# Limiting how many row-scatter DMAs the GpSimd queue keeps in flight in the routing phase

A Trainium2 kernel in raw Bass, reviewed for correctness before it was run.

## The reference

~~~python
import numpy as np
import jax
import jax.numpy as jnp
def _softmax(x, axis=-1):
    return jax.nn.softmax(x, axis=axis)
def _gelu(x):
    return jax.nn.gelu(x, approximate=True)
def _silu(x):
    return jax.nn.silu(x)
def _sigmoid(x):
    return jax.nn.sigmoid(x)
def _layernorm(x, axis=-1, eps=1e-05):
    m = jnp.mean(x, axis=axis, keepdims=True)
    v = jnp.var(x, axis=axis, keepdims=True)
    return (x - m) / jnp.sqrt(v + eps)
def _scatter_add(tgt, idx, src, axis=0):
    return tgt.at[idx].add(src)
def _segment_sum(src, seg, n):
    return jax.ops.segment_sum(src, seg, n)
kernel_name = 'mk_adaln_ffn_d1_seqx_r8_98e348'
def setup_inputs(seed: int=0):
    np.random.seed(seed)
    _w = jnp.asarray
    def _rec_inputs():
        import jax
        import jax.numpy as jnp
        _rk = jax.random.key(seed)
        x = -7.109e-05 + 0.9999 * jax.random.normal(jax.random.fold_in(_rk, 1), (128, 32, 256), jnp.float32)
        _lenS = 32 - jax.random.randint(jax.random.fold_in(_rk, 7), (128,), 0, max(1, 32 // 4) + 1, jnp.int32)
        _lenS2 = 32 - jax.random.randint(jax.random.fold_in(_rk, 8), (128,), 0, max(1, 32 // 4) + 1, jnp.int32)
        itok_B_1_198 = jax.random.randint(jax.random.fold_in(_rk, 11), (128,), 1, 199, jnp.int32)
        return (x, itok_B_1_198)
    x, itok_B_1_198 = _rec_inputs()
    def _L0_cond_setup():
        import jax, jax.numpy as jnp
        import numpy as np
        B, C, T = (128, 32, 256)
        S, D = (200, 32)
        key = jax.random.key(seed)
        k1, k2, k3 = jax.random.split(key, 3)
        x = jax.random.normal(k1, (B, C, T), dtype=jnp.float32)
        conditions = jax.random.randint(k2, (B,), 0, S, dtype=jnp.int64)
        weights = jax.random.normal(k3, (S, C, D), dtype=jnp.float32) / jnp.sqrt(jnp.float32(C))
        return {'x': x, 'conditions': conditions, 'weights': weights}
    _L0_cond_all = _L0_cond_setup()
    _L0_cond_in = {k: v for k, v in _L0_cond_all.items() if k in ('weights',)}
    del _L0_cond_all
    def _L0_ffn_setup():
        import jax, jax.numpy as jnp
        import numpy as np
        H, LAT, INTER, E, G, TOPK_G, TOP_K = (256, 128, 128, 32, 4, 2, 8)
        SHARED_INTER = 512
        ROUTED_SCALE = 2.5
        B, S = (2, 128)
        def relu2(x):
            return jnp.square(jax.nn.relu(x))
        key = jax.random.key(seed)
        ks = jax.random.split(key, 9)
        w = 0.02
        return {'hidden_states': jax.random.normal(ks[0], (B, S, H), jnp.float32), 'gate_w': jax.random.normal(ks[1], (E, H), jnp.float32) * w, 'gate_bias': jax.random.normal(ks[2], (E,), jnp.float32) * w, 'fc1_w': jax.random.normal(ks[3], (LAT, H), jnp.float32) * w, 'fc2_w': jax.random.normal(ks[4], (H, LAT), jnp.float32) * w, 'w1': jax.random.normal(ks[5], (E, INTER, LAT), jnp.float32) * w, 'w2': jax.random.normal(ks[6], (E, LAT, INTER), jnp.float32) * w, 'shared_up_w': jax.random.normal(ks[7], (SHARED_INTER, H), jnp.float32) * w, 'shared_down_w': jax.random.normal(ks[8], (H, SHARED_INTER), jnp.float32) * w}
    _L0_ffn_all = _L0_ffn_setup()
    _L0_ffn_in = {k: v for k, v in _L0_ffn_all.items() if k in ('gate_w', 'gate_bias', 'fc1_w', 'fc2_w', 'w1', 'w2', 'shared_up_w', 'shared_down_w')}
    del _L0_ffn_all
    return {'x': x, 'itok_B_1_198': itok_B_1_198, 'L0_cond_weights': _L0_cond_in['weights'], 'L0_ffn_gate_w': _L0_ffn_in['gate_w'], 'L0_ffn_gate_bias': _L0_ffn_in['gate_bias'], 'L0_ffn_fc1_w': _L0_ffn_in['fc1_w'], 'L0_ffn_fc2_w': _L0_ffn_in['fc2_w'], 'L0_ffn_w1': _L0_ffn_in['w1'], 'L0_ffn_w2': _L0_ffn_in['w2'], 'L0_ffn_shared_up_w': _L0_ffn_in['shared_up_w'], 'L0_ffn_shared_down_w': _L0_ffn_in['shared_down_w']}
def reference(x, itok_B_1_198, L0_cond_weights, L0_ffn_gate_w, L0_ffn_gate_bias, L0_ffn_fc1_w, L0_ffn_fc2_w, L0_ffn_w1, L0_ffn_w2, L0_ffn_shared_up_w, L0_ffn_shared_down_w):
    import jax
    import jax.numpy as jnp
    def _L0_cond_ref(x, conditions, weights):
        import jax, jax.numpy as jnp
        import numpy as np
        B, C, T = (128, 32, 256)
        S, D = (200, 32)
        w = weights[conditions]
        return jnp.einsum('bct,bcd->bdt', x, w)
    def _L0_ffn_ref(hidden_states, gate_w, gate_bias, fc1_w, fc2_w, w1, w2, shared_up_w, shared_down_w):
        import jax, jax.numpy as jnp
        import numpy as np
        H, LAT, INTER, E, G, TOPK_G, TOP_K = (256, 128, 128, 32, 4, 2, 8)
        SHARED_INTER = 512
        ROUTED_SCALE = 2.5
        B, S = (2, 128)
        def relu2(x):
            return jnp.square(jax.nn.relu(x))
        orig_shape = hidden_states.shape
        x = hidden_states.reshape(-1, H)
        T = x.shape[0]
        logits = jnp.einsum('th,eh->te', x.astype(jnp.float32), gate_w)
        scores = jax.nn.sigmoid(logits)
        sb = scores + gate_bias
        grp = sb.reshape(T, G, E // G)
        group_scores = jax.lax.top_k(grp, 2)[0].sum(-1)
        _, gidx = jax.lax.top_k(group_scores, TOPK_G)
        gmask = jax.nn.one_hot(gidx, G, dtype=sb.dtype).sum(1)
        masked = jnp.where(gmask[:, :, None] > 0, grp, -jnp.inf).reshape(T, E)
        _, topi = jax.lax.top_k(masked, TOP_K)
        wsel = jnp.take_along_axis(scores, topi, axis=1)
        wsel = wsel / wsel.sum(-1, keepdims=True) * ROUTED_SCALE
        cw = jnp.zeros((T, E), jnp.float32).at[jnp.arange(T)[:, None], topi].add(wsel)
        x_lat = x @ fc1_w.T
        h = relu2(jnp.einsum('tl,eil->eti', x_lat, w1))
        h = h * cw.T[:, :, None]
        y_lat = jnp.einsum('eti,eli->tl', h, w2)
        routed = y_lat @ fc2_w.T
        shared = relu2(x @ shared_up_w.T) @ shared_down_w.T
        return (shared + routed).reshape(orig_shape)
    x = x + _L0_ffn_ref(_L0_cond_ref(x, itok_B_1_198, L0_cond_weights), L0_ffn_gate_w, L0_ffn_gate_bias, L0_ffn_fc1_w, L0_ffn_fc2_w, L0_ffn_w1, L0_ffn_w2, L0_ffn_shared_up_w, L0_ffn_shared_down_w)
    return x
_drawn_inputs = setup_inputs
def setup_inputs(seed=0):
    import zlib
    import numpy as np
    out = dict(_drawn_inputs(seed))
    spreads = {}
    factors = {'L0_ffn_gate_w': 8.0,
     'L0_ffn_gate_bias': 8.0,
     'L0_ffn_fc1_w': 8.0,
     'L0_ffn_fc2_w': 8.0,
     'L0_ffn_w1': 8.0,
     'L0_ffn_w2': 8.0,
     'L0_ffn_shared_up_w': 8.0,
     'L0_ffn_shared_down_w': 8.0}
    for name, (base, spread) in spreads.items():
        noise = np.random.default_rng([zlib.crc32(name.encode()), seed]).standard_normal(out[name].shape)
        drawn = base * np.exp(spread * noise) if base else spread * noise
        out[name] = jnp.asarray(drawn.astype(out[name].dtype))
    for name, factor in factors.items():
        out[name] = (out[name] * factor).astype(out[name].dtype)
    return out
~~~

## The kernel before

This version passed the check below.

Parts that the change does not touch are left out, as marked.

~~~python
from contextlib import ExitStack
import concourse.bass as bass
from concourse import mybir
B, C, H = 128, 32, 256
EXPERTS, LAT, INTER = 32, 128, 128
GROUPS, TOP_GROUPS, TOP_K = 4, 2, 8
GROUP_SIZE = EXPERTS // GROUPS
SHARED = 512
ROUTED_SCALE = 2.5
P = 128
TOKENS = B * C
BANK = 512
BT = BANK // P
BLOCKS = TOKENS // BANK
TILES = TOKENS // P
BATCH_TILE = P // C
HALVES = H // P
UNIT = 2 * BANK
SHARED_CHUNKS = SHARED // P
SHARED_UNITS = BLOCKS * 2
X_RING = 7
XC_RING = 4
SID_RING = 8
S_RING = 4
BATCHES = BLOCKS // 2
NB = 2 * BT
SLOTS = TOKENS * TOP_GROUPS
X_TILES = SLOTS // BANK + GROUPS - 1
REGION = TOKENS + BANK
DUMMY = GROUPS * REGION
ROWS = DUMMY + BANK
PER_GROUP = GROUP_SIZE + 1
ROW = LAT + GROUPS * PER_GROUP
PAIRS = GROUP_SIZE // 2
SHIFT = float(1 << 20)
BIG = 1e38
TAKEN = -3e38
TINY = 1e-30
WARM_UP = 80
DMA = 16
UP0 = 0
DOWN0 = UP0 + HALVES * SHARED
GF = LAT + EXPERTS
GF0 = DOWN0 + SHARED_CHUNKS * H
FC2_0 = GF0 + HALVES * GF
SMALL = FC2_0 + H
REST = SMALL - GF0
K0 = 0
TRI0 = K0 + GROUPS * BLOCKS
TILE0 = TRI0 + GROUPS * GROUPS
FIRST0 = TILE0 + X_TILES * GROUPS
REGION0 = FIRST0 + X_TILES
TABLE_CONSTS = REGION0 + GROUPS
T_ROW, T_GROUP, T_COL, T_NEED = (n * X_TILES for n in range(4))
T_PAD = 4 * X_TILES
TABLE = T_PAD + GROUPS
def adaln_ffn(nc, x, cond, cond_w, gate_b, ids, pad_rows, region, table_consts, up_w, down_w, rest_w, experts_raw, out):
    f32, f32r, i32 = mybir.dt.float32, mybir.dt.float32r, mybir.dt.int32
    ALU, ACT, AX = mybir.AluOpType, mybir.ActivationFunctionType, mybir.AxisListType
    x_rows = x.rearrange("b c h -> (b c) h").rearrange("(n p) h -> p n h", p=P)
    out_rows = out[0:TOKENS, :].rearrange("(n p) h -> p n h", p=P)
    cond_dram = nc.dram_tensor("cond_dram", (B, C, C), f32).ap()
    rows_dram = nc.dram_tensor("rows_dram", (ROWS, ROW), f32).ap()
    w_dram = nc.dram_tensor("w_dram", (GROUPS, P, PAIRS, 2, 2, 2 * P), f32).ap()
    s_dram = nc.dram_tensor("s_dram", (S_RING, PER_GROUP, BANK), f32).ap()
    with ExitStack() as ctx:
        def sb(name, shape, dt=f32):
            return ctx.enter_context(nc.sbuf_tensor(name, shape, dt))
        def sem(name):
            return ctx.enter_context(nc.semaphore(name))
        def sems(name, n):
            return [sem(f"{name}{i}") for i in range(n)]
        x_in = sb("x_in", [P, X_RING, BT, H])
        cond_bd = sb("cond_bd", [P, TILES, P])
        scale_ring = cond_bd[:, :, :].rearrange("q n d -> q (n d)").rearrange("q (u t) -> q u t", u=PAIRS)
        cond_sb = sb("cond_sb", [P, 1], i32)
        xc_hi = sb("xc_hi", [P, XC_RING, HALVES, BANK], f32r)
        xc_lo = sb("xc_lo", [P, XC_RING, HALVES, BANK], f32r)
        small_hi = sb("small_hi", [P, SMALL], f32r)
        small_lo = sb("small_lo", [P, SMALL], f32r)
        w_ring = sb("w_ring", [P, 2, PAIRS, 2, 2, 2 * P], f32r)
        scaled = sb("scaled", [P, 2, UNIT])
        act_full = sb("act_full", [P, 2, UNIT])
        act_hi = sb("act_hi", [P, 2, UNIT], f32r)
        act_lo = sb("act_lo", [P, 2, UNIT], f32r)
        rows_sb = sb("rows_sb", [P, 2, BT, LAT])
        sid_sb = sb("sid_sb", [P, SID_RING, BT, PER_GROUP], i32)
        s_t = sb("s_t", [P, 2, BANK])
        x_hi, x_lo = (t[:, 0, :, :] for t in (xc_hi, xc_lo))
        y_hi, y_lo = (t[:, 1, 0, :] for t in (xc_hi, xc_lo))
        res = sb("res", [P, 2, UNIT])
        payload = sb("payload", [P, BATCHES, NB, ROW])
        ident = sb("ident", [P, P])
        tri = sb("tri", [P, P])
        ones = sb("ones", [P, P])
        bias_sb = sb("bias_sb", [P, EXPERTS])
        ids_sb = sb("ids_sb", [P, TILES], i32)
        region_sb = sb("region_sb", [P, GROUPS])
        consts_sb = sb("consts_sb", [1, TABLE_CONSTS])
        zero = sb("zero", [P, 1])
        table_load = sb("table_load", [P, 1])
        before = sb("before", [P, GROUPS, GROUPS])
        scores = sb("scores", [P, 2, NB, EXPERTS])
        biased, work, masked, left = (
            rows_sb[:, n // 2, 2 * (n % 2):2 * (n % 2) + 2, :].rearrange("q j l -> q (j l)")
            .rearrange("q (n e) -> q n e", e=EXPERTS) for n in range(4))
        cw, root, nonzero = (s_t[:, n // 2, (n % 2) * NB * EXPERTS:(n % 2 + 1) * NB * EXPERTS]
                             .rearrange("q (n e) -> q n e", e=EXPERTS) for n in range(3))
        top8 = sb("top8", [P, NB, 8])
        first, count, second, group_score, rank_at, low, high = (
            sb(n, [P, NB, GROUPS])
            for n in ("first", "count", "second", "group_score", "rank_at", "low", "high"))
        group_gt, group_eq = (sb(n, [P, NB, GROUPS, GROUPS]) for n in ("group_gt", "group_eq"))
        total = sb("total", [P, NB])
        chosen = sb("chosen", [P, BATCHES, NB, GROUPS])
        so_far = sb("so_far", [P, BATCHES, GROUPS])
        batch_sum = sb("batch_sum", [P, GROUPS])
        at = sb("at", [P, 2, NB])
        slot_idx = sb("slot_idx", [P, BATCHES, 2, NB], i32)
        counts = sb("counts", [1, GROUPS])
        t_gt = sb("t_gt", [1, GROUPS, BLOCKS])
        t_n = sb("t_n", [1, GROUPS])
        t_tri = sb("t_tri", [1, GROUPS, GROUPS])
        t_end = sb("t_end", [1, GROUPS])
        t_skip = sb("t_skip", [1, GROUPS])
        t_past = sb("t_past", [1, X_TILES, GROUPS])
        t_jump = sb("t_jump", [1, X_TILES, GROUPS])
        t_group = sb("t_group", [1, X_TILES])
        t_row = sb("t_row", [1, X_TILES])
        table = sb("table", [1, TABLE], i32)
        raw_up = scaled[:, 0, :]
        raw_down = scaled[:, 1, :]
        raw_rest = act_full[:, 0, 0:REST]
        raw_experts = res[:, :, :]
        cond_rows = rows_sb[:, :, :, :].rearrange("q a j l -> q (a j l)")
        h_banks = ctx.enter_context(nc.psum_tensor("h_banks", [P, 2, UNIT], f32))
        y_banks = ctx.enter_context(nc.psum_tensor("y_banks", [P, UNIT], f32))
        t_banks = ctx.enter_context(nc.psum_tensor("t_banks", [P, 2, BANK], f32))
        rank_ps = t_banks[:, 0, 2 * GF:2 * GF + NB * GROUPS].rearrange("q (n g) -> q n g", g=GROUPS)
        count_ps = t_banks[:, 1, 2 * GF:2 * GF + GROUPS]
        gf_tiles = t_banks[:, :, 0:2 * GF].rearrange("q a (m c) -> q a m c", c=GF)
        x_loaded = sems("x_loaded", X_RING)
        cond_idx_loaded = sem("cond_idx_loaded")
        bias_loaded = sem("bias_loaded")
        consts_loaded = sem("consts_loaded")
        up_loaded = sem("up_loaded")
        down_loaded = sem("down_loaded")
        rest_loaded = sem("rest_loaded")
        raw_loaded = sem("raw_loaded")
        cond_gathered = sem("cond_gathered")
        cond_stored = sems("cond_stored", 2)
        cond_loaded = sems("cond_loaded", 2)
        shared_stored = sems("shared_stored", X_RING)
        w_stored = [sems(f"w_stored{slot}_", 2) for slot in range(2)]
        dummy_stored = sem("dummy_stored")
        out_zeroed = sem("out_zeroed")
        pads_stored = sem("pads_stored")
        rows_scattered = sem("rows_scattered")
        rows_loaded = sems("rows_loaded", 2)
        sid_loaded = sems("sid_loaded", SID_RING)
        w_loaded = [sems(f"w_loaded{slot}_", PAIRS) for slot in range(2)]
        s_stored = sems("s_stored", S_RING)
        scale_loaded = sems("scale_loaded", PAIRS)
        out_added = sem("out_added")
        const_step = sem("const_step")
        consts_ready = sem("consts_ready")
        cond_zeroed = sem("cond_zeroed")
        ids_ready = sem("ids_ready")
        xc_ready = sem("xc_ready")
        lat_ready = sem("lat_ready")
        up_ready = sem("up_ready")
        down_done = sem("down_done")
        rank_ready = sem("rank_ready")
        x_transposed = sem("x_transposed")
        s_transposed = sem("s_transposed")
        h_ready = sem("h_ready")
        experts_done = sem("experts_done")
        fc2_done = sem("fc2_done")
        table_loaded = sem("table_loaded")
        wt_hi = sem("wt_hi")
        w_hi = sem("w_hi")
        xc_hi_ready = sem("xc_hi_ready")
        lat_copied = sem("lat_copied")
        scores_ready = sem("scores_ready")
        root_ready = sem("root_ready")
        relu_ready = sem("relu_ready")
        act_hi_ready = sem("act_hi_ready")
        act_full_ready = sem("act_full_ready")
        x_hi_ready = sem("x_hi_ready")
        s_t_copied = sem("s_t_copied")
        y_hi_ready = sem("y_hi_ready")
        res_ready = sem("res_ready")
        wt_lo = sem("wt_lo")
        w_lo = sem("w_lo")
        xc_lo_ready = sem("xc_lo_ready")
        gate_step = sem("gate_step")
        chosen_ready = sem("chosen_ready")
        rank_read = sem("rank_read")
        so_far_ready = sem("so_far_ready")
        cw_ready = sem("cw_ready")
        s_ready = sem("s_ready")
        idx_ready = sem("idx_ready")
        table_ready = sem("table_ready")
        scaled_ready = sem("scaled_ready")
        act_lo_ready = sem("act_lo_ready")
        shared_added = sem("shared_added")
        x_lo_ready = sem("x_lo_ready")
        y_lo_ready = sem("y_lo_ready")
        block = ctx.enter_context(nc.Block())
        slot_of = {}
        def unit_of(i, u):
            return SHARED_UNITS + PAIRS * i + u
        def three(w_hi, w_lo, v_hi, v_lo):
            return ((w_hi, v_hi), (w_lo, v_hi), (w_hi, v_lo))
        def scatters(k):
            return (k + 1) * TOP_GROUPS * NB * DMA
        @block.sync
        def _(sp):
            sp.dma_start(cond_sb[:, :], cond.rearrange("(b a) -> b a", a=1)).then_inc(cond_idx_loaded, DMA)
            def load_x(b):
                sp.dma_start(x_in[:, b % X_RING, :, :], x_rows[:, BT * b:BT * (b + 1), :])\
                    .then_inc(x_loaded[b % X_RING], DMA)
            def load_raw(g):
                if g > 0:
                    sp.wait_ge(w_hi, 2 * g)
                    sp.wait_ge(w_lo, 2 * g)
                sp.dma_start(raw_experts, experts_raw[g]).then_inc(raw_loaded, DMA)
            sp.dma_start(raw_rest, rest_w).then_inc(rest_loaded, DMA)
            load_x(0)
            half = B // 2
            sp.wait_ge(cond_gathered, DMA)
            for h in range(2):
                sp.dma_start(cond_dram[h * half:(h + 1) * half].rearrange("b c d -> b (c d)"),
                             cond_rows[h * half:(h + 1) * half, :]).then_inc(cond_stored[h], DMA)
            load_x(1)
            sp.wait_ge(cond_zeroed, 1)
            for h in range(2):
                sp.wait_ge(cond_stored[h], DMA)
                tiles = slice(h * TILES // 2, (h + 1) * TILES // 2)
                for j in range(BATCH_TILE):
                    sp.dma_start(
                        cond_bd[C * j:C * (j + 1), tiles, C * j:C * (j + 1)],
                        cond_dram[h * half:(h + 1) * half].rearrange("(g j) c d -> j c g d", j=BATCH_TILE)[j],
                    ).then_inc(cond_loaded[h], DMA)
                if h == 0:
                    sp.dma_start(raw_up, up_w).then_inc(up_loaded, DMA)
                    sp.dma_start(raw_down, down_w).then_inc(down_loaded, DMA)
            load_x(2)
            load_raw(0)
            load_x(3)
            sp.dma_start(bias_sb[:, :], gate_b.rearrange("(a e) -> a e", a=1).to_broadcast([P, EXPERTS]))\
                .then_inc(bias_loaded, DMA)
            sp.dma_start(ids_sb[:, :], ids).then_inc(consts_loaded, DMA)
            sp.dma_start(region_sb[:, :], region).then_inc(consts_loaded, DMA)
            sp.dma_start(consts_sb[:, :], table_consts).then_inc(consts_loaded, DMA)
            sp.dma_start(rows_dram[DUMMY:ROWS, :], pad_rows).then_inc(dummy_stored, DMA)
            sp.dma_start(out[TOKENS:TOKENS + BANK, 0:ROW], pad_rows).then_inc(out_zeroed, DMA)
            sp.dma_start(out[TOKENS:TOKENS + BANK, ROW:H], pad_rows[:, 0:H - ROW]).then_inc(out_zeroed, DMA)
            for b in range(4, X_RING):
                load_x(b)
            def store_shared(b):
                sp.wait_ge(shared_added, b + 1)
                sp.dma_start(out_rows[:, BT * b:BT * (b + 1), :], x_in[:, b % X_RING, :, :])\
                    .then_inc(shared_stored[b % X_RING], DMA)
            def store_split(g):
                for w in range(2):
                    sp.wait_ge(w_hi, 2 * g + w + 1)
                    sp.wait_ge(w_lo, 2 * g + w + 1)
                    sp.dma_start(w_dram[g, :, :, w], w_ring[:, g % 2, :, w].bitcast(f32)).then_inc(w_stored[g % 2][w], DMA)
            def next_x(b):
                sp.wait_ge(shared_stored[b % X_RING], DMA)
                load_x(b + X_RING)
            store_split(0)
            load_raw(1)
            store_shared(0)
            next_x(0)
            store_split(1)
            load_raw(2)
            store_shared(1)
            store_split(2)
            load_raw(3)
            store_shared(2)
            store_split(3)
            store_shared(3)
            row_of, group_of, col_of, need_of = [], [], [], []
            def read_table(i):
                row_of.append(sp.value_load(table[0:1, T_ROW + i:T_ROW + i + 1], min_val=0, max_val=DUMMY))
                col_of.append(sp.value_load(table[0:1, T_COL + i:T_COL + i + 1], min_val=LAT,
                                            max_val=ROW - PER_GROUP))
            def load_rows(i):
                if i >= 2:
                    sp.wait_ge(x_transposed, i - 1)
                src = rows_dram[bass.ds(row_of[i], BANK), 0:LAT].rearrange("(p j) l -> p j l", j=BT)
                sp.dma_start(rows_sb[:, i % 2, :, :], src).then_inc(rows_loaded[i % 2], DMA)
            def load_sid(i):
                if i >= SID_RING:
                    sp.wait_ge(out_added, (i - SID_RING + 1) * BT * DMA)
                src = rows_dram[bass.ds(row_of[i], BANK), bass.ds(col_of[i], PER_GROUP)]
                sp.dma_start(sid_sb[:, i % SID_RING, :, :].bitcast(f32), src.rearrange("(p j) c -> p j c", j=BT))\
                    .then_inc(sid_loaded[i % SID_RING], DMA)
            def read_group(i):
                group_of.append(sp.value_load(table[0:1, T_GROUP + i:T_GROUP + i + 1], min_val=0, max_val=GROUPS - 1))
                need_of.append(sp.value_load(table[0:1, T_NEED + i:T_NEED + i + 1], min_val=0, max_val=1))
            def load_weights(i, u):
                if i >= 2:
                    sp.wait_ge(experts_done, PAIRS * (i - 2) + u + 1)
                src = w_dram[bass.ds(group_of[i], 1), :, u].rearrange("a p w h c -> (a p) w h c")
                sp.dma_start(w_ring[:, i % 2, u].bitcast(f32), src, cond=need_of[i]).then_inc(w_loaded[i % 2][u], DMA)
            def load_scale(i, u):
                if i > 0:
                    sp.wait_ge(scaled_ready, PAIRS * (i - 1) + u + 1)
                if u == 0:
                    sp.wait_ge(s_stored[i % S_RING], (i // S_RING + 1) * DMA)
                src = s_dram[i % S_RING, 2 * u:2 * u + 2, :].rearrange("e t -> (e t)").rearrange("(a n) -> a n", a=1)
                sp.dma_start(scale_ring[:, u, :], src.to_broadcast([P, UNIT])).then_inc(scale_loaded[u], DMA)
            store_shared(4)
            sp.wait_ge(table_ready, 1)
            for g in range(GROUPS):
                pad = sp.value_load(table[0:1, T_PAD + g:T_PAD + g + 1], min_val=g * REGION,
                                    max_val=g * REGION + TOKENS)
                sp.dma_start(rows_dram[bass.ds(pad, BANK), :], pad_rows).then_inc(pads_stored, DMA)
            for i in range(4):
                read_table(i)
            for i in range(2):
                read_group(i)
            for slot in range(2):
                for w in range(2):
                    sp.wait_ge(w_stored[slot][w], GROUPS // 2 * DMA)
            for u in range(PAIRS):
                for i in range(2):
                    load_weights(i, u)
            store_shared(5)
            sp.wait_ge(pads_stored, GROUPS * DMA)
            sp.wait_ge(dummy_stored, DMA)
            sp.wait_ge(rows_scattered, scatters(BATCHES - 1))
            load_sid(0)
            load_rows(0)
            for i in range(1, 3):
                load_sid(i)
            load_rows(1)
            load_sid(3)
            store_shared(6)
            for u in range(PAIRS):
                load_scale(0, u)
            load_rows(2)
            store_shared(7)
            for i in range(X_TILES):
                for u in range(PAIRS):
                    if u == 3 and i + 4 < X_TILES:
                        read_table(i + 4)
                        load_sid(i + 4)
                    if u == 3 and i + 3 < X_TILES:
                        load_rows(i + 3)
                    if i + 1 < X_TILES:
                        if u == 0 and i > 0:
                            read_group(i + 1)
                        load_scale(i + 1, u)
                        if i > 0:
                            load_weights(i + 1, u)
            sp.wait_ge(out_added, X_TILES * BT * DMA)
        @block.gpsimd
        def _(pool):
            pool.memset(zero[:, :], 0.0).then_inc(const_step, 1)
            pool.memset(ident[:, :], 0.0).then_inc(const_step, 1)
            pool.memset(before[:, :, :], 0.0).then_inc(const_step, 1)
            pool.memset(tri[:, :], 0.0).then_inc(const_step, 1)
            pool.wait_ge(const_step, 4)
            pool.affine_select(out=ident[:, :], in_=ident[:, :], compare_op=ALU.not_equal, fill=1.0, base=0,
                               pattern=[[-1, P]], channel_multiplier=1).then_inc(consts_ready, 1)
            pool.wait_ge(cond_idx_loaded, DMA)
            pool.indirect_dma_start(
                cond_rows, None, cond_w.rearrange("s c d -> s (c d)"),
                bass.IndirectOffsetOnAxis(ap=cond_sb[:, 0:1], axis=0)).then_inc(cond_gathered, DMA)
            pool.memset(cond_bd[:, :, :], 0.0).then_inc(cond_zeroed, 1)
            pool.affine_select(out=before[:, :, :], in_=before[:, :, :], compare_op=ALU.is_ge, fill=1.0, base=0,
                               pattern=[[-1, GROUPS], [1, GROUPS]], channel_multiplier=0).then_inc(consts_ready, 1)
            pool.affine_select(out=tri[:, :], in_=tri[:, :], compare_op=ALU.is_ge, fill=1.0, base=0,
                               pattern=[[-1, P]], channel_multiplier=1).then_inc(consts_ready, 1)
            pool.memset(ones[:, :], 1.0).then_inc(consts_ready, 1)
            def set_ids(k):
                if k == 0:
                    pool.wait_ge(consts_loaded, 3 * DMA)
                dst = payload[:, k, :, LAT:ROW].bitcast(i32).rearrange("q n (g c) -> q n g c", c=PER_GROUP)
                pool.tensor_copy(dst[:, :, :, GROUP_SIZE],
                                 ids_sb[:, NB * k:NB * (k + 1)].unsqueeze(2).to_broadcast([P, NB, GROUPS]))\
                    .then_inc(ids_ready, 1)
            def scatter(k):
                pool.wait_ge(ids_ready, k + 1)
                pool.wait_ge(lat_copied, 2 * k + 2)
                pool.wait_ge(s_ready, k + 1)
                pool.wait_ge(idx_ready, k + 1)
                for n in range(NB):
                    for which in range(TOP_GROUPS):
                        pool.indirect_dma_start(
                            rows_dram, bass.IndirectOffsetOnAxis(ap=slot_idx[:, k, which, n:n + 1], axis=0),
                            payload[:, k, n, :], None).then_inc(rows_scattered, DMA)
            for k in range(BATCHES):
                set_ids(k)
            scatter(0)
            scatter(1)
            scatter(2)
            scatter(3)
            for b in range(BLOCKS):
                if b >= BLOCKS - X_RING:
                    pool.wait_ge(shared_stored[b % X_RING], (b // X_RING + 1) * DMA)
            pool.wait_ge(out_zeroed, 2 * DMA)
            for i in range(X_TILES):
                pool.wait_ge(sid_loaded[i % SID_RING], (i // SID_RING + 1) * DMA)
                if i > 0:
                    pool.wait_ge(out_added, i * BT * DMA)
                for j in range(BT):
                    if j % 2 == 0:
                        pool.wait_ge(res_ready, 2 * i + j // 2 + 1)
                    pool.indirect_dma_start(
                        out, bass.IndirectOffsetOnAxis(ap=sid_sb[:, i % SID_RING, j, GROUP_SIZE:PER_GROUP], axis=0),
                        res[:, i % 2, j * H:(j + 1) * H], None, compute_op=ALU.add).then_inc(out_added, DMA)
        @block.tensor
        def _(pe):
            pe.wait_ge(consts_ready, 1)
            for _ in range(WARM_UP):
                pe.transpose(y_banks[:, 0:P], ident[:, :], ident[:, :])
            turn = [0]
            slot_user = {}
            def take_slot(kind, n):
                s = turn[0] % 2
                turn[0] += 1
                if s in slot_user:
                    free, count_of_free = slot_user[s]
                    pe.wait_ge(free, count_of_free)
                slot_user[s] = ({"p": xc_lo_ready, "u": relu_ready, "e": scaled_ready}[kind], n + 1)
                slot_of[kind, n] = s
                return s
            def project(b):
                pe.wait_ge(x_loaded[b % X_RING], (b // X_RING + 1) * DMA)
                if b % BATCHES == 0:
                    pe.wait_ge(cond_loaded[b // BATCHES], BATCH_TILE * DMA)
                s = take_slot("p", b)
                for a in range(HALVES):
                    for g in range(BT):
                        last = pe.matmul(h_banks[:, s, a * BANK + g * P:a * BANK + (g + 1) * P],
                                         x_in[:, b % X_RING, g, a * P:(a + 1) * P], cond_bd[:, b * BT + g, :],
                                         start=True, stop=True)
                last.then_inc(xc_ready, 1)
            def gate_and_latent(b):
                pe.wait_ge(xc_hi_ready, b + 1)
                pe.wait_ge(xc_lo_ready, b + 1)
                if b == 0:
                    pe.wait_ge(wt_hi, 1)
                    pe.wait_ge(wt_lo, 1)
                else:
                    pe.wait_ge(lat_copied, b)
                    pe.wait_ge(scores_ready, b)
                    if b % 2 == 0:
                        pe.wait_ge(rank_read, b // 2)
                for j in range(BT):
                    terms = [t for a in range(HALVES) for t in three(
                        *(v[:, b % XC_RING, a, j * P:(j + 1) * P] for v in (xc_hi, xc_lo)),
                        *(w[:, GF0 + a * GF:GF0 + (a + 1) * GF] for w in (small_hi, small_lo)))]
                    for n, (v, w) in enumerate(terms):
                        last = pe.matmul(gf_tiles[:, j // 2, j % 2, :], v, w, start=n == 0, stop=n == len(terms) - 1)
                last.then_inc(lat_ready, 1)
            def rank(k):
                pe.wait_ge(consts_ready, 4)
                pe.wait_ge(chosen_ready, k + 1)
                if k > 0:
                    pe.wait_ge(so_far_ready, k)
                pe.matmul(rank_ps[:, :, :], tri[:, :], chosen[:, k, :, :], start=True, stop=False)
                for d in range(1, NB):
                    last = pe.matmul(rank_ps[:, d:NB, :], ones[:, :], chosen[:, k, 0:NB - d, :], start=False,
                                     stop=k == 0 and d == NB - 1)
                if k > 0:
                    last = pe.matmul(rank_ps[:, :, :], ones[:, :],
                                     so_far[:, k - 1, :].unsqueeze(1).to_broadcast([P, NB, GROUPS]),
                                     start=False, stop=True)
                last.then_inc(rank_ready, 1)
            def count_all():
                pe.wait_ge(so_far_ready, BATCHES)
                pe.matmul(count_ps, ones[:, :], so_far[:, BATCHES - 1, :], start=True, stop=True)\
                    .then_inc(rank_ready, 1)
            def shared_up(u):
                b = u // 2
                if u == 0:
                    pe.wait_ge(wt_hi, 3)
                    pe.wait_ge(wt_lo, 3)
                pe.wait_ge(xc_hi_ready, b + 1)
                pe.wait_ge(xc_lo_ready, b + 1)
                s = take_slot("u", u)
                for m in range(2):
                    k = 2 * (u % 2) + m
                    terms = [t for a in range(HALVES) for t in three(
                        *(w[:, UP0 + a * SHARED + k * P:UP0 + a * SHARED + (k + 1) * P] for w in (small_hi, small_lo)),
                        *(v[:, b % XC_RING, a, :] for v in (xc_hi, xc_lo)))]
                    for n, (w, v) in enumerate(terms):
                        last = pe.matmul(h_banks[:, s, m * BANK:(m + 1) * BANK], w, v,
                                         start=n == 0, stop=n == len(terms) - 1)
                last.then_inc(up_ready, 1)
            def shared_down(u):
                b, slot = divmod(u, 2)
                pe.wait_ge(act_hi_ready, u + 1)
                pe.wait_ge(act_lo_ready, u + 1)
                if b > 0 and slot == 0:
                    pe.wait_ge(shared_added, b)
                for j in range(BT):
                    terms = []
                    for m in range(2):
                        k = 2 * slot + m
                        cols = slice(m * BANK + j * P, m * BANK + (j + 1) * P)
                        terms += three(act_hi[:, slot, cols], act_lo[:, slot, cols],
                                       *(w[:, DOWN0 + k * H:DOWN0 + (k + 1) * H] for w in (small_hi, small_lo)))
                    for n, (v, w) in enumerate(terms):
                        last = pe.matmul(y_banks[:, j * H:(j + 1) * H], v, w,
                                         start=slot == 0 and j % 2 == 0 and n == 0,
                                         stop=slot == 1 and j % 2 == 1 and n == len(terms) - 1)
                last.then_inc(down_done, 1)
            def transpose_x(i):
                pe.wait_ge(rows_loaded[i % 2], (i // 2 + 1) * DMA)
                pe.wait_ge(s_t_copied, min(i + 2, X_TILES) if i > 0 else 1)
                for j in range(BT):
                    last = pe.transpose(t_banks[:, 0, j * P:(j + 1) * P], rows_sb[:, i % 2, j, :], ident[:, :])
                last.then_inc(x_transposed, 1)
            def transpose_s(i):
                pe.wait_ge(sid_loaded[i % SID_RING], (i // SID_RING + 1) * DMA)
                if i == 0:
                    pe.wait_ge(lat_copied, BLOCKS)
                    pe.wait_ge(scores_ready, BLOCKS)
                    pe.wait_ge(rank_read, BATCHES)
                else:
                    pe.wait_ge(x_hi_ready, max(1, i - 1))
                    pe.wait_ge(x_lo_ready, max(1, i - 1))
                if i == 2:
                    pe.wait_ge(s_t_copied, 2)
                pe.transpose(t_banks[0:BT * PER_GROUP, 0, 0:P],
                             sid_sb[:, i % SID_RING, :, :].rearrange("q j c -> q (j c)").bitcast(f32), ident[:, :])\
                    .then_inc(s_transposed, 1)
            def experts_up(i, u):
                if u == 0:
                    pe.wait_ge(x_hi_ready, i + 1)
                    pe.wait_ge(x_lo_ready, i + 1)
                pe.wait_ge(w_loaded[i % 2][u], (i // 2 + 1) * DMA)
                s = take_slot("e", PAIRS * i + u)
                for m in range(2):
                    e = slice(m * P, (m + 1) * P)
                    terms = three(w_ring[:, i % 2, u, 0, 0, e], w_ring[:, i % 2, u, 0, 1, e],
                                  x_hi[:, i % 2, :], x_lo[:, i % 2, :])
                    for n, (w, v) in enumerate(terms):
                        last = pe.matmul(h_banks[:, s, m * BANK:(m + 1) * BANK], w, v, start=n == 0, stop=n == 2)
                last.then_inc(h_ready, 1)
            def experts_down(i, u):
                unit = unit_of(i, u)
                if u == 0:
                    if i >= 2:
                        pe.wait_ge(y_hi_ready, i - 1)
                        pe.wait_ge(y_lo_ready, i - 1)
                    else:
                        pe.wait_ge(shared_added, BLOCKS)
                pe.wait_ge(act_hi_ready, unit + 1)
                y = y_banks[:, (i % 2) * BANK:(i % 2 + 1) * BANK]
                for n in range(3):
                    if n == 2:
                        pe.wait_ge(act_lo_ready, unit + 1)
                    for m in range(2):
                        e = slice(m * P, (m + 1) * P)
                        w = w_ring[:, i % 2, u, 1, 1 if n == 1 else 0, e]
                        v = (act_lo if n == 2 else act_hi)[:, u % 2, m * BANK:(m + 1) * BANK]
                        last = pe.matmul(y, w, v, start=u == 0 and n == 0 and m == 0,
                                         stop=u == PAIRS - 1 and n == 2 and m == 1)
                last.then_inc(experts_done, 1)
            def fc2(i, part):
                if part == 0:
                    pe.wait_ge(y_hi_ready, i + 1)
                    pe.wait_ge(y_lo_ready, i + 1)
                if i == 0 and part == 0:
                    pe.wait_ge(table_ready, 1)
                else:
                    pe.wait_ge(res_ready, 2 * i + part)
                for m in range(2):
                    cols = slice((2 * part + m) * P, (2 * part + m + 1) * P)
                    terms = three(y_hi[:, cols], y_lo[:, cols],
                                  small_hi[:, FC2_0:FC2_0 + H], small_lo[:, FC2_0:FC2_0 + H])
# ... lines 580 to 806 left out
        def _(dve):
# ... lines 808 to 869 left out
            def pick_groups(k):
# ... lines 871 to 884 left out
                dve.tensor_scalar(chosen[:, k, :, :].rearrange("q n g -> q (n g)"), per_group(count),
                                  TOP_GROUPS - 0.5, None, ALU.is_lt).then_inc(chosen_ready, 1)
                step(dve.tensor_scalar(per_group(count), per_group(count), TOP_GROUPS - 0.5, -BIG,
                                       ALU.is_gt, ALU.mult))
                dve.wait_ge(chosen_ready, k + 1)
# ... lines 890 to 1106 left out
def kernel(x, itok_B_1_198, L0_cond_weights, L0_ffn_gate_w, L0_ffn_gate_bias, L0_ffn_fc1_w, L0_ffn_fc2_w,
# ... lines 1108 to 1122 left out
    table_consts = np.concatenate([
        np.tile(BANK * np.arange(BLOCKS), GROUPS), (group[None, :] <= group[:, None]).reshape(-1),
# ... lines 1125 to 1133 left out
    for name, value in given.items():
        a = np.ascontiguousarray(value)
        arrays[f"in_{name}"] = a
        args[name] = nc.dram_tensor(f"in_{name}", a.shape, mybir.dt.from_np(a.dtype), kind="ExternalInput").ap()
    out = nc.dram_tensor("out_x", (TOKENS + BANK, H), mybir.dt.float32, kind="ExternalOutput").ap()
# ... lines 1139 to 1142 left out
~~~

## The change

The routing phase scatters each token's payload row into `rows_dram` twice, with sixteen indirect DMAs per batch from the GpSimd queue. The change bounds how far the queue runs ahead. From the seventh scatter of a batch on, GpSimd waits on `rows_scattered` until the scatter `WRITES_AHEAD` places earlier is counted, so that about six writes are outstanding and other DMA traffic can get between them. Destinations, payload and the final count that the loader waits for stay as they were.

~~~diff
--- before.py
+++ after.py
@@ -21,8 +21,9 @@
 X_RING = 7
 XC_RING = 4
 SID_RING = 8
 S_RING = 4
+WRITES_AHEAD = 6
 BATCHES = BLOCKS // 2
 NB = 2 * BT
 SLOTS = TOKENS * TOP_GROUPS
 X_TILES = SLOTS // BANK + GROUPS - 1
@@ -390,8 +391,12 @@
                 pool.wait_ge(s_ready, k + 1)
                 pool.wait_ge(idx_ready, k + 1)
                 for n in range(NB):
                     for which in range(TOP_GROUPS):
+                        under_way = TOP_GROUPS * n + which
+                        if under_way >= WRITES_AHEAD:
+                            pool.wait_ge(rows_scattered,
+                                         scatters(k - 1) + (under_way - WRITES_AHEAD + 1) * DMA)
                         pool.indirect_dma_start(
                             rows_dram, bass.IndirectOffsetOnAxis(ap=slot_idx[:, k, which, n:n + 1], axis=0),
                             payload[:, k, n, :], None).then_inc(rows_scattered, DMA)
             for k in range(BATCHES):
~~~

## The check

The check is the build for the chip, then a run in the instruction-level simulator with its race detector on. The run must end, and the outputs must be finite and agree with the reference within bounds. The ways it can end:

A. it passes
B. a data race: two accesses to the same memory (SBUF, PSUM or DRAM) that nothing orders, a PSUM bank conflict among them
C. a semaphore race: a wait that different increments can meet, or an increment or clear that is not ordered with a wait and can change what the wait sees
D. deadlock or hang: instructions wait on each other for ever, whether the build finds the cycle, the simulator stops, or the run times out
E. NaN or inf turns up in an output or on the way
F. wrong values: finite, but they differ from the reference by more than the check allows
G. a read of memory that was never written or still holds another tile's data, or an access out of bounds
H. the build refuses the kernel: no space, an operand or instruction that the hardware rules do not allow, or a check of the builder such as low-precision accumulation
I. the chip stops the program with an error

## The review, before the run

**Counts.** `NB` is 8 and `TOP_GROUPS` is 2, so one batch issues 16 scatters and `scatters(k)` is 256(k+1). `scatters(-1)` is 0, so batch 0 has the right base. In batch k at `under_way` = u, 16k+u scatters have been issued, worth 256k+16u. The new wait asks for 256k+16(u-5). With u=6 in batch 0 that is 16 of 96 issued, and with u=15 in batch 3 it is 928 of 1008. Every target is covered by DMAs already issued, so GpSimd cannot wait on its own future work.

**Deadlock through other engines.** Each scatter's inputs are established before it is issued, by `ids_ready`, `lat_copied`, `s_ready` and `idx_ready`. The new waits depend only on DMA completion. SP's `sp.wait_ge(rows_scattered, scatters(BATCHES - 1))` still asks for 1024, the total of 64 scatters. No cycle is visible.

**Data.** The payload slice of each batch and its `slot_idx` columns are separate storage, unchanged by the edit. The destinations are the same slots as before. The pad rows and dummy rows keep their own semaphores. The first reads of `rows_dram` stay behind the full counts of `rows_scattered`, `pads_stored` and `dummy_stored`. No shape, dtype, bank or arithmetic changes, so values, NaN, uninitialised reads and capacity are no new risk. No semaphore is added.

**What the intermediate waits mean.** This is the place that deserves the least trust. All 64 scatters increment one semaphore with `.then_inc(rows_scattered, DMA)`. Before the change its only visible wait was for 1024, a value that needs every increment and so has one meaning.

Now `pool.wait_ge(rows_scattered, scatters(k - 1) + (under_way - WRITES_AHEAD + 1) * DMA)` waits for partial sums while several contributors are in flight. At u=6 in batch 0, six scatters are outstanding and the target is 16. Any one of the six can supply 16, and so can a mix of early engine increments from several.

The expression is meant to say that scatter 0 has finished, but nothing makes scatter 0 the one that satisfies it. In later batches the first six scatters are issued without a new wait while the tail of the previous batch may be in flight. The wait for 272 in batch 1 therefore has still more candidate increments.

Issuing from one queue does not repair this. The Trainium skill's "DMA: Bandwidth & Descriptors" says a DMA's sixteen increments come from engines that finish independently. It adds that a later DMA's early completions can fill an earlier one's count, and it asks for one semaphore per in-flight slot.

Much of the rest of the kernel follows that rule. `x_loaded`, `shared_stored`, `sid_loaded`, `s_stored`, `scale_loaded` and `w_loaded` are arrays with one semaphore per slot. `cond_stored` is split in two although both stores come from SP. `out_added` is shared, but `pool.wait_ge(out_added, i * BT * DMA)` waits for everything issued before the next tile starts. The new wait is the one visible place that takes a partial count from a shared DMA semaphore.

No data access relies on the ambiguous wait, since it is only a throttle. A detector that looks only at memory accesses would let it through. A detector that checks whether a wait can be met by different increments should report it at the first throttled scatter of batch 0. A safe form would be a ring of `WRITES_AHEAD` semaphores, each waited on before its slot is used again.

**Chances.** A 22%, B 2%, C 72%, D 1%, E 0.5%, F 0.5%, G 0.5%, H 1%, I 0.5%.

Forecast: C.

## The result

The version failed with a semaphore race.

~~~text
SemaphoreRace: Pool (I-2225) waits for semaphore $133 rows_scattered >= 16, which can be met by Pool (I-2207) (incremented it to 16) and also by Pool (I-2222) (incremented it to 96): on hardware the wait may pass after either.
~~~

## The repair

A later version passed the same check. Against the failing version:

~~~diff
--- before.py
+++ after.py
@@ -16,19 +16,19 @@
 BATCH_TILE = P // C
 HALVES = H // P
 UNIT = 2 * BANK
 SHARED_CHUNKS = SHARED // P
 SHARED_UNITS = BLOCKS * 2
 X_RING = 7
 XC_RING = 4
 SID_RING = 8
 S_RING = 4
-WRITES_AHEAD = 6
+WRITES_AHEAD = 3
 BATCHES = BLOCKS // 2
 NB = 2 * BT
 SLOTS = TOKENS * TOP_GROUPS
 X_TILES = SLOTS // BANK + GROUPS - 1
 REGION = TOKENS + BANK
 DUMMY = GROUPS * REGION
 ROWS = DUMMY + BANK
 PER_GROUP = GROUP_SIZE + 1
 ROW = LAT + GROUPS * PER_GROUP
@@ -150,19 +150,19 @@
         raw_loaded = sem("raw_loaded")
         cond_gathered = sem("cond_gathered")
         cond_stored = sems("cond_stored", 2)
         cond_loaded = sems("cond_loaded", 2)
         shared_stored = sems("shared_stored", X_RING)
         w_stored = [sems(f"w_stored{slot}_", 2) for slot in range(2)]
         dummy_stored = sem("dummy_stored")
         out_zeroed = sem("out_zeroed")
         pads_stored = sem("pads_stored")
-        rows_scattered = sem("rows_scattered")
+        rows_scattered = sems("rows_scattered", WRITES_AHEAD)
         rows_loaded = sems("rows_loaded", 2)
         sid_loaded = sems("sid_loaded", SID_RING)
         w_loaded = [sems(f"w_loaded{slot}_", PAIRS) for slot in range(2)]
         s_stored = sems("s_stored", S_RING)
         scale_loaded = sems("scale_loaded", PAIRS)
         out_added = sem("out_added")
         const_step = sem("const_step")
         consts_ready = sem("consts_ready")
         cond_zeroed = sem("cond_zeroed")
@@ -207,20 +207,20 @@
         shared_added = sem("shared_added")
         x_lo_ready = sem("x_lo_ready")
         y_lo_ready = sem("y_lo_ready")
         block = ctx.enter_context(nc.Block())
         slot_of = {}
         def unit_of(i, u):
             return SHARED_UNITS + PAIRS * i + u
         def three(w_hi, w_lo, v_hi, v_lo):
             return ((w_hi, v_hi), (w_lo, v_hi), (w_hi, v_lo))
-        def scatters(k):
-            return (k + 1) * TOP_GROUPS * NB * DMA
+        def scatters(t):
+            return -(-(t - t % WRITES_AHEAD) // WRITES_AHEAD) * TOP_GROUPS * DMA
         @block.sync
         def _(sp):
             sp.dma_start(cond_sb[:, :], cond.rearrange("(b a) -> b a", a=1)).then_inc(cond_idx_loaded, DMA)
             def load_x(b):
                 sp.dma_start(x_in[:, b % X_RING, :, :], x_rows[:, BT * b:BT * (b + 1), :])\
                     .then_inc(x_loaded[b % X_RING], DMA)
             def load_raw(g):
                 if g > 0:
                     sp.wait_ge(w_hi, 2 * g)
@@ -327,19 +327,20 @@
             for slot in range(2):
                 for w in range(2):
                     sp.wait_ge(w_stored[slot][w], GROUPS // 2 * DMA)
             for u in range(PAIRS):
                 for i in range(2):
                     load_weights(i, u)
             store_shared(5)
             sp.wait_ge(pads_stored, GROUPS * DMA)
             sp.wait_ge(dummy_stored, DMA)
-            sp.wait_ge(rows_scattered, scatters(BATCHES - 1))
+            for t in range(TILES, TILES + WRITES_AHEAD):
+                sp.wait_ge(rows_scattered[t % WRITES_AHEAD], scatters(t))
             load_sid(0)
             load_rows(0)
             for i in range(1, 3):
                 load_sid(i)
             load_rows(1)
             load_sid(3)
             store_shared(6)
             for u in range(PAIRS):
                 load_scale(0, u)
@@ -386,25 +387,23 @@
                                  ids_sb[:, NB * k:NB * (k + 1)].unsqueeze(2).to_broadcast([P, NB, GROUPS]))\
                     .then_inc(ids_ready, 1)
             def scatter(k):
                 pool.wait_ge(ids_ready, k + 1)
                 pool.wait_ge(lat_copied, 2 * k + 2)
                 pool.wait_ge(s_ready, k + 1)
                 pool.wait_ge(idx_ready, k + 1)
                 for n in range(NB):
                     for which in range(TOP_GROUPS):
-                        under_way = TOP_GROUPS * n + which
-                        if under_way >= WRITES_AHEAD:
-                            pool.wait_ge(rows_scattered,
-                                         scatters(k - 1) + (under_way - WRITES_AHEAD + 1) * DMA)
+                        if which == 0 and n >= WRITES_AHEAD:
+                            pool.wait_ge(rows_scattered[(NB * k + n) % WRITES_AHEAD], scatters(NB * k + n))
                         pool.indirect_dma_start(
                             rows_dram, bass.IndirectOffsetOnAxis(ap=slot_idx[:, k, which, n:n + 1], axis=0),
-                            payload[:, k, n, :], None).then_inc(rows_scattered, DMA)
+                            payload[:, k, n, :], None).then_inc(rows_scattered[(NB * k + n) % WRITES_AHEAD], DMA)
             for k in range(BATCHES):
                 set_ids(k)
             scatter(0)
             scatter(1)
             scatter(2)
             scatter(3)
             for b in range(BLOCKS):
                 if b >= BLOCKS - X_RING:
                     pool.wait_ge(shared_stored[b % X_RING], (b // X_RING + 1) * DMA)
~~~

## Which parts matter

Each of these was run through the same check:

- only the part of the repair at lines 25 to 25 (from `WRITES_AHEAD = 6`) of the failing version: failed with a semaphore race, as before
- only the part of the repair at lines 216 to 217 (from `def scatters(k):`) of the failing version: was refused by the build ("ValueError: I-2225: sem-ge-imm wait on semaphore #133 (rows_scattered) compares with -16, which the hardware reads as unsigned 4294967280. A wait value must be between 0 and 2147483647. /   line 1145, in kernel: result = run_bass_kernel_spmd(nc, [arrays], core_ids=[0])")
- the repair without its part at lines 25 to 25 (from `WRITES_AHEAD = 6`) of the failing version: passed the check
- the repair without its part at lines 216 to 217 (from `def scatters(k):`) of the failing version: deadlocked ("DeadlockException: Deadlock detected! / simulate(): machine quiescent with 8 timeline(s) still parked — deadlock: /   core 0 I-2227: parked on SemWait { wait: SyncWait { sync_type: semaphore, id: 133, ant_name: Some("rows_scattered0"), wait_mode: sem_ge_imm, wait_value: Some(1024), wait_reg: None }, receive_overhead_ns: 8 }")

## Why

**The fault.** All 64 scatters incremented one semaphore through `.then_inc(rows_scattered, DMA)`. The change then made GpSimd wait on partial sums of it while several scatters were in flight.

In batch 0 `scatters(k - 1)` is `scatters(-1)`, which is 0. The first wait comes at `under_way` = 6, with target 0 + (6 - 6 + 1) * 16 = 16. No other trip asks for 16. Six scatters have been issued by then, worth 96.

The message matches. The scatter that brought the count to 16 is the first, I-2207. The one that brought it to 96 = 6 * 16 is the sixth, I-2222, the last one issued before the wait. Nothing makes all sixteen increments of the first scatter land before any of the sixth's, so the value 16 does not say whose completion was seen. By the same arithmetic the four scatters between them could meet the wait too; the message lists only two.

The old version had one visible wait on this semaphore, for 1024. That is the full total, so it could be met in only one way.

**What removes it.** The repair makes `rows_scattered` an array. Tile t = `NB * k + n` increments only element t % `WRITES_AHEAD`, by 32 for its two scatters. Because `t - t % WRITES_AHEAD` is a multiple of `WRITES_AHEAD` and the two minus signs cancel, the new `scatters(t)` equals (t // `WRITES_AHEAD`) * 32. That is every increment issued on the element before tile t.

Each wait therefore asks for the full count issued so far. At a batch start the first tiles go out without a wait, so one element can have two tiles in flight. The next wait on that element includes both. With a ring of 3, t = 11 waits for 96, which covers tiles 2, 5 and 8.

SP's final wait becomes a loop over t = 32, 33 and 34, asking 320, 352 and 352. Those are the totals of 10, 11 and 11 tiles, 32 in all. This is a cure: a wait now passes only when the writes it stands for have landed.

**What the part runs decide.** `WRITES_AHEAD = 3` does nothing for the race. Alone it failed as before, and the repair without it passed. It keeps the bound at about six writes of one batch, since the ring now counts tiles of two scatters; with 6 it would be about twelve.

The new `scatters` is needed but not sufficient:

- Alone it was refused. In the old call `scatters(-1)` becomes -32, and adding 16 gives the printed -16.
- Without it, the old formula gives `scatters(3)` = 1024. GpSimd parks on `rows_scattered0` at tile 3, when only tile 0's 32 has been issued on that element. Its remaining scatters stand behind the wait in its own queue, and the element would never exceed 352 in any case.

**Not settled.** The array, the new increments, the per-tile wait and the SP loop were not run apart from each other. A full-drain wait on the single semaphore, or no throttle at all as in the version before, would also fit the argument. The first is not run; the second passed.

## On a chip

On a chip the wait could pass before the first scatter has landed, because the Trainium skill's page "DMA: Bandwidth & Descriptors" says a DMA's increments come from independent engines and a later DMA's can fill an earlier one's count. In the code shown the wait only throttles, and SP still waits for the full 1024 before it reads the rows, so the visible effect is a looser bound and not wrong data. No chip run is shown.

## The review in hindsight

The forecast was right, and so was the place. The deciding step was to list what was outstanding at the first throttled scatter: "At u=6 in batch 0, six scatters are outstanding and the target is 16." The tool's two values, 16 and 96, are those numbers. The proposed ring of semaphores is in substance the repair, which uses it per tile.

One sentence was too broad: "The new wait is the one visible place that takes a partial count from a shared DMA semaphore." `load_sid` also does so, with `sp.wait_ge(out_added, (i - SID_RING + 1) * BT * DMA)` on a semaphore that all scatter-adds share. That wait is safe because GpSimd runs `pool.wait_ge(out_added, i * BT * DMA)` before each later tile, so no later increment exists until the earlier tile's are complete. The review cited that GpSimd line but did not carry it to the SP wait. The slip did not affect the forecast.

## What to carry to other kernels

When a change adds a wait on a DMA semaphore, count how many increments can have been issued on it, by any engine, by the time the wait passes. If the target is lower and nothing orders the DMAs still in flight, different ones of them can meet the wait, even when they come from one queue. Give in-flight work a ring of semaphores and check that each wait asks for everything that can have been issued on its element by then, or that what it leaves out is ordered after what it counts. When the helper that computes targets changes meaning, check every caller with its first arguments: here the new helper with the old callers gave -16, and the old helper with the new callers gave 1024 and a deadlock.
